# A change to a kernel

A Trainium2 kernel in Tile for eight cores. Each change is traced through the code before it is run; then its result is given, and at the end why.

## The inputs

From the reference program:

~~~python
kernel_name = 'mk_hybrid_d1_jaxref_r8_706317'
~~~

The reference program's inputs, by name, type and shape, before any split over the cores:

~~~text
L0_attn_a_hidden_states: bfloat16 [8, 256, 256]
L0_attn_a_wq: bfloat16 [256, 256]
L0_attn_a_wk: bfloat16 [256, 256]
L0_attn_a_wv: bfloat16 [256, 256]
L0_attn_a_wo: bfloat16 [256, 256]
L0_attn_a_bern_u: bfloat16 [1, 16]
L0_attn_b_wq: bfloat16 [256, 3072]
L0_attn_b_wkv_a: bfloat16 [256, 128]
L0_attn_b_wkv_b: bfloat16 [64, 4096]
L0_attn_b_wo: bfloat16 [2048, 256]
L0_attn_b_kv_norm_scale: bfloat16 [64]
L0_ffn_W_gate: bfloat16 [16, 256]
L0_ffn_W_qkv: bfloat16 [768, 256]
~~~

## The kernel

This version passes the check below. Parts that the changes do not touch are left out, as marked.

~~~python
import ml_dtypes
import numpy as np
from concourse import mybir
F32 = mybir.dt.float32
BF = mybir.dt.bfloat16
H = mybir.dt.float16
U32 = mybir.dt.uint32
ALU = mybir.AluOpType
AX = mybir.AxisListType
AF = mybir.ActivationFunctionType
ALL = ("core_a", "core_b", "hbm")
NEG = -1.0e30
NMM, NSC, NW = 3, 4, 28
def input_shard_spec():
    return {
        "L0_attn_a_hidden_states": (ALL, None, None),
        "L0_attn_b_wq": (None, ALL),
        "L0_attn_b_wkv_b": (None, ALL),
        "L0_attn_b_wo": (ALL, None),
    }
def _consts():
    p = np.arange(128)
# ... lines 23 to 28 left out
    m16 = np.zeros((128, 2, 16), np.float32)
    for hg in range(2):
        m16[p, hg, hg * 8 + p // 16] = 1
    parts["m16"] = m16.reshape(128, 32)
    blkm = np.zeros((128, 256), np.float32)
# ... lines 34 to 36 left out
    rk = np.zeros((128, 128), np.float32)
# ... lines 38 to 64 left out
def kernel(tc, ins, outs):
# ... lines 66 to 73 left out
    with tc.sbuf_pool(name="cst", bufs=1) as cp, tc.sbuf_pool(name="wrk", bufs=2) as wp_, tc.psum_pool(name="ps", bufs=1) as pp:
        lane = [0]
        class Lane:
            def tile(self, shape, dt, name, bufs=2):
                return wp_.tile(shape, dt, name=f"{name}_{lane[0]}", bufs=bufs)
        wp = Lane()
        def ps_mm(dt=F32):
            return pp.tile([128, 512 if dt == F32 else 1024], dt, name="mm", tag="mm", bufs=NMM)
        def ps_sc(dt=F32):
            return pp.tile([128, 512 if dt == F32 else 1024], dt, name="sc", tag="sc", bufs=NSC)
        def ps_o():
            return pp.tile([128, 512], F32, name="po", tag="po", bufs=1)
        mm = nc.tensor.matmul
        V, S, G, T = nc.vector, nc.scalar, nc.gpsimd, nc.tensor
        cb = cp.tile([128, blob.shape[1]], BF, name="cb")
        def C(name):
            o, n = offs[name]
            return cb[:, o:o + n]
        x0 = cp.tile([128, 2, 256], BF, name="x0")
        nc.sync.dma_start(out=x0[:], in_=xin[0].rearrange("(t p) d -> p t d", p=128))
        wraw = {}
        def load_w(name, eng):
            w = ins[name]
            r = w.shape[0] // 128
            t = cp.tile([128, r, 256], BF, name="raw_" + name)
            eng.dma_start(out=t[:], in_=w.rearrange("(t p) d -> p t d", p=128))
            wraw[name] = t
        io = offs["ident"][1]
        nc.scalar.dma_start(out=cb[:, 0:io], in_=cdram[:, 0:io])
        load_w("L0_attn_a_wk", nc.sync)
        load_w("L0_attn_a_wq", nc.scalar)
        neghalf = cp.tile([128, 1], F32, name="neghalf")
        G.memset(neghalf[:], -0.5)
        dumpow = cp.tile([128, 1], F32, name="dumpow")
        wz = cp.tile([128, 256], BF, name="wz")
        V.memset(wz[:], 0.0)
        dummy = cp.tile([128, 1], F32, name="dummy")
        S.activation(out=dummy[:], in_=wz[:, 0:1], func=AF.Exp)
        G.tensor_tensor(out=dumpow[:], in0=dummy[:], in1=neghalf[:], op=ALU.pow)
        tabA = cp.tile([128, 2, 256], F32, name="tabA")
        nc.sync.dma_start(out=tabA[:], in_=tdram[:].rearrange("p (a b) -> p a b", a=2))
        nc.sync.dma_start(out=cb[:, io:n1], in_=cdram[:, io:n1])
        load_w("L0_attn_a_wv", nc.sync)
        vbe = C("vbe").rearrange("p (a b c) -> p a b c", a=4, b=4)
        wqb = cp.tile([128, 2, 384], BF, name="wqb")
        nc.sync.dma_start(out=wqb[:], in_=ins["L0_attn_b_wq"].rearrange("(t p) d -> p t d", p=128))
        wkvb = cp.tile([64, 512], BF, name="wkvb")
        nc.sync.dma_start(out=wkvb[:], in_=ins["L0_attn_b_wkv_b"][:])
        wob = cp.tile([128, 2, 256], BF, name="wob")
        nc.sync.dma_start(out=wob[:], in_=ins["L0_attn_b_wo"].rearrange("(t p) d -> p t d", p=128))
        bu = cp.tile([16, 1], BF, name="bu")
        nc.sync.dma_start(out=bu[:], in_=ins["L0_attn_a_bern_u"].rearrange("o h -> h o"), allow_slow_non_contiguous=True)
        load_w("L0_attn_a_wo", nc.sync)
        load_w("L0_ffn_W_qkv", nc.sync)
        nc.sync.dma_start(out=cb[:, n1:], in_=cdram[:, n1:])
        wg_raw = cp.tile([16, 256], BF, name="wg_raw")
        nc.sync.dma_start(out=wg_raw[:], in_=ins["L0_ffn_W_gate"][:])
        wkvx = cp.tile([128, 2, 192], BF, name="wkvx")
        nc.sync.dma_start(out=wkvx[:, :, 0:128], in_=ins["L0_attn_b_wkv_a"].rearrange("(t p) d -> p t d", p=128))
        scl = cp.tile([128, 64], BF, name="scl")
        nc.sync.dma_start(out=scl[:], in_=ins["L0_attn_b_kv_norm_scale"][:].rearrange("(o d) -> o d", o=1).to_broadcast([128, 64]))
        tabB = cp.tile([128, 3, 256], H, name="tabB")
        nc.sync.dma_start(out=tabB[:], in_=tbdram[:].rearrange("p (a b) -> p a b", a=3))
        ident = C("ident")
        ident32 = cp.tile([128, 128], F32, name="ident32")
        V.tensor_copy(out=ident32[:], in_=ident)
        ident16 = cp.tile([128, 128], H, name="ident16")
        V.tensor_copy(out=ident16[:], in_=ident)
        ident16 = ident16[:]
        def rsqrt(var_ap, eps, scale=None):
            ve = wp.tile([128, 1], F32, name="ve")
            if scale is None:
                V.tensor_scalar(out=ve[:], in0=var_ap, scalar1=eps, scalar2=None, op0=ALU.add)
            else:
                V.tensor_scalar(out=ve[:], in0=var_ap, scalar1=scale, scalar2=eps, op0=ALU.mult, op1=ALU.add)
            rs = wp.tile([128, 1], F32, name="rs", bufs=4)
            G.tensor_tensor(out=rs[:], in0=ve[:], in1=neghalf[:], op=ALU.pow)
            return rs
        def ln_t(x_ap, hi, lo=None, clamp=False):
            st = wp.tile([128, 6], F32, name="bst")
            V.bn_stats(out=st[:], in_=x_ap)
            mv = wp.tile([128, 2], F32, name="bmv")
            V.bn_aggr(out=mv[:], in_=st[:])
            rs = rsqrt(mv[:, 1:2], 1e-5)
            dt = H if lo is None else F32
            h = wp.tile([128, 256], dt, name="hln" if lo is None else "hln32")
            V.tensor_scalar(out=h[:], in0=x_ap, scalar1=mv[:, 0:1], scalar2=rs[:], op0=ALU.subtract, op1=ALU.mult)
            if clamp:
                V.tensor_scalar(out=h[:], in0=h[:], scalar1=-10000.0, scalar2=10000.0, op0=ALU.max, op1=ALU.min)
            tp = ps_mm(dt)
            for i in range(2):
                T.transpose(tp[:, i * 128:i * 128 + 128], h[:, i * 128:i * 128 + 128], ident16 if lo is None else ident32[:])
            src = tp[:, 0:256].rearrange("p (a b) -> p a b", a=2)
            if lo is None:
                V.tensor_copy(out=hi, in_=src)
            else:
                S.copy(out=hi, in_=src)
                V.tensor_tensor(out=lo, in0=src, in1=hi, op=ALU.subtract)
        def transpose_w(raw, nrow, dst, eng):
            for half in range(2):
                for r0 in range(0, nrow, 4):
                    n = min(4, nrow - r0)
                    tp = ps_mm(BF)
                    for r in range(n):
                        T.transpose(tp[:, r * 128:r * 128 + 128], raw[:, r0 + r, half * 128:half * 128 + 128], ident)
                    if eng == "v":
                        V.tensor_copy(out=dst[:, half, r0 * 128:(r0 + n) * 128], in_=tp[:, 0:n * 128])
                    else:
                        S.copy(out=dst[:, half, r0 * 128:(r0 + n) * 128], in_=tp[:, 0:n * 128])
        def rot_cols(dst, src, n, d2, eng):
            s4 = src.rearrange("p a (n d) -> p a n d", n=n)
            d4 = dst.rearrange("p a (n d) -> p a n d", n=n)
            eng.tensor_scalar(out=d4[:, :, :, 0:d2], in0=s4[:, :, :, d2:2 * d2], scalar1=-1.0, scalar2=None, op0=ALU.mult)
            eng.tensor_copy(out=d4[:, :, :, d2:2 * d2], in_=s4[:, :, :, 0:d2])
        wps = ps_o()
        for _ in range(NW):
            mm(wps[:, 0:256], lhsT=wz[:, 0:128], rhs=wz[:], start=True, stop=True)
        hT = cp.tile([128, 2, 256], H, name="hTa")
        hTl = cp.tile([128, 2, 256], H, name="hTal")
        wqT = cp.tile([128, 2, 256], BF, name="wqT")
        wqR = cp.tile([128, 2, 256], BF, name="wqR")
        wkT = cp.tile([128, 2, 256], BF, name="wkT")
        wkR = cp.tile([128, 2, 256], BF, name="wkR")
        wvT = cp.tile([128, 2, 256], BF, name="wvT")
        for t in range(2):
            lane[0] = t
            ln_t(x0[:, t, :], hT[:, :, t * 128:t * 128 + 128], hTl[:, :, t * 128:t * 128 + 128], clamp=True)
        vbd = cp.tile([128, 256], H, name="vbd")
        G.memset(vbd[:], 0.0)
        va_m = cp.tile([128, 16, 17], H, name="va_m")
        va_l = cp.tile([128, 16, 17], H, name="va_l")
        G.memset(va_m[:, :, 16:17], 1.0)
        G.memset(va_l[:, :, 16:17], 0.0)
        vbdl = cp.tile([128, 256], H, name="vbdl")
        G.memset(vbdl[:], 0.0)
        m8t = cp.tile([128, 8, 160], BF, name="m8t")
        G.tensor_copy(out=m8t[:], in_=C("mask8")[:, :, None].to_broadcast([128, 8, 160]))
        m8 = m8t[:]
        lane[0] = 0
        transpose_w(wraw["L0_attn_a_wk"], 2, wkT, "s")
        rot_cols(wkR[:], wkT[:], 16, 8, V)
        lane[0] = 1
        transpose_w(wraw["L0_attn_a_wq"], 2, wqT, "s")
        rot_cols(wqR[:], wqT[:], 16, 8, V)
        lane[0] = 0
        transpose_w(wraw["L0_attn_a_wv"], 2, wvT, "s")
        kr = cp.tile([128, 2, 160], H, name="kr")
        krl = cp.tile([128, 2, 160], H, name="krl")
        qr = cp.tile([128, 2, 256], H, name="qr")
        qrl = cp.tile([128, 2, 256], H, name="qrl")
        kbd = cp.tile([128, 2, 8, 160], H, name="kbd")
        kbe = cp.tile([128, 2, 8, 32], H, name="kbe")
        kbdl = cp.tile([128, 2, 8, 160], H, name="kbdl")
        kbel = cp.tile([128, 2, 8, 32], H, name="kbel")
        for hg in range(2):
            lane[0] = hg
            pk, pq = ps_sc(), ps_sc()
            for ps, ws in ((pk, (wkT, wkR)), (pq, (wqT, wqR))):
                for c, w in enumerate(ws):
                    for half in range(2):
                        for x in (hT, hTl):
                            mm(ps[:, c * 256:c * 256 + 256], lhsT=w[:, half, hg * 128:hg * 128 + 128], rhs=x[:, half, :], start=half == 0 and x is hT, stop=half == 1 and x is hTl)
            ka = wp.tile([128, 2, 160], F32, name="ka", bufs=1)
            qa = wp.tile([128, 2, 256], F32, name="qa", bufs=1)
            s3 = pk[:].rearrange("p (a b) -> p a b", a=2)
            for (a, b, c) in ((0, 128, 128), (128, 153, 0), (153, 160, 0)):
                V.tensor_tensor(out=ka[:, :, a:b], in0=s3[:, :, c:c + b - a], in1=tabA[:, :, c:c + b - a], op=ALU.mult)
            V.tensor_tensor(out=ka[:, 0], in0=ka[:, 0], in1=ka[:, 1], op=ALU.add)
            S.copy(out=kr[:, hg], in_=ka[:, 0])
            V.tensor_tensor(out=qa[:], in0=pq[:].rearrange("p (a b) -> p a b", a=2), in1=tabA[:], op=ALU.mult)
            V.tensor_tensor(out=kbd[:, hg], in0=kr[:, hg, None, :].to_broadcast([128, 8, 160]), in1=m8, op=ALU.mult)
            G.tensor_copy(out=kbe[:, hg], in_=kbd[:, hg, :, 128:160])
            V.tensor_tensor(out=qa[:, 0], in0=qa[:, 0], in1=qa[:, 1], op=ALU.add)
            S.copy(out=qr[:, hg], in_=qa[:, 0])
            (V if hg == 0 else G).tensor_tensor(out=krl[:, hg], in0=ka[:, 0], in1=kr[:, hg], op=ALU.subtract)
            (V if hg == 0 else G).tensor_tensor(out=kbdl[:, hg], in0=krl[:, hg, None, :].to_broadcast([128, 8, 160]), in1=m8, op=ALU.mult)
            G.tensor_copy(out=kbel[:, hg], in_=kbdl[:, hg, :, 128:160])
            G.tensor_tensor(out=qrl[:, hg], in0=qa[:, 0], in1=qr[:, hg], op=ALU.subtract)
        lane[0] = 0
        pv = ps_o()
        for half in range(2):
            for x in (hT, hTl):
                mm(pv[:, 0:256], lhsT=x[:, half, 128:256], rhs=wvT[:, half, :], start=half == 0 and x is hT, stop=False)
        hTe = cp.tile([128, 2, 2, 128], H, name="hTe")
        lane[0] = 1
        pe = ps_sc()
        for half in range(2):
            for i, x in enumerate((hT, hTl)):
                G.tensor_copy(out=hTe[:, i, half].rearrange("p (a b) -> p a b", a=4), in_=x[:, half, None, 0:32].to_broadcast([128, 4, 32]))
                mm(pe[:, 0:256], lhsT=hTe[:, i, half], rhs=wvT[:, half, :], start=half == 0 and i == 0, stop=half == 1 and i == 1)
        for half in range(2):
            for i, x in enumerate((hT, hTl)):
                mm(pe[0:16, 256:512], lhsT=x[:, half, 128:129].to_broadcast([128, 16]), rhs=wvT[:, half, :], start=half == 0 and i == 0, stop=half == 1 and i == 1)
        vb32 = wp.tile([128, 4, 4, 16], F32, name="vb32", bufs=1)
        vbh = cp.tile([128, 4, 4, 17], H, name="vbh")
        vbl = cp.tile([128, 4, 4, 17], H, name="vbl")
        V.tensor_tensor(out=vb32[:], in0=pe[:, 0:256].rearrange("p (a b c) -> p a b c", a=4, b=4), in1=vbe[:, :, :, 0:16], op=ALU.mult)
        G.tensor_copy(out=vbh[:, :, :, 16:17], in_=vbe[:, :, :, 16:17])
        G.memset(vbl[:, :, :, 16:17], 0.0)
        S.copy(out=vbh[:, :, :, 0:16], in_=vb32[:])
        V.tensor_tensor(out=vbl[:, :, :, 0:16], in0=vb32[:], in1=vbh[:, :, :, 0:16], op=ALU.subtract)
        q255 = cp.tile([128, 2, 2, 16], H, name="q255")
        for i, x in enumerate((qr, qrl)):
            V.tensor_tensor(out=q255[:, i], in0=x[:, :, 255:256].to_broadcast([128, 2, 16]), in1=C("m16").rearrange("p (a b) -> p a b", a=2), op=ALU.mult)
        p255 = ps_mm()
        for hg in range(2):
            mm(p255[0:16, 0:160], lhsT=q255[:, 0, hg, :], rhs=kr[:, hg, :], start=hg == 0, stop=False)
            mm(p255[0:16, 0:160], lhsT=q255[:, 1, hg, :], rhs=kr[:, hg, :], start=False, stop=False)
            mm(p255[0:16, 0:160], lhsT=q255[:, 0, hg, :], rhs=krl[:, hg, :], start=False, stop=hg == 1)
        nm255 = cp.tile([16, 1], F32, name="nm255")
        V.tensor_reduce(out=nm255[:], in_=p255[0:16, 0:153], axis=AX.X, op=ALU.max, negate=True)
        nb255 = cp.tile([16, 1], F32, name="nb255")
        V.tensor_scalar(out=nb255[:], in0=nm255[:], scalar1=0.25, scalar2=None, op0=ALU.mult)
        e255 = cp.tile([16, 160], F32, name="e255")
        z255 = cp.tile([16, 1], F32, name="z255")
        S.activation(out=e255[:, 0:153], in_=p255[0:16, 0:153], func=AF.Exp, bias=nb255[:], scale=0.25, accum_out=z255[:])
        sws = cp.tile([16, 4], F32, name="sws")
        V.reduce_sum(out=sws[:, 0:1], in_=e255[:, 1:128], axis=AX.X)
        V.tensor_scalar(out=sws[:, 1:2], in0=z255[:], scalar1=1e-6, scalar2=None, op0=ALU.mult)
        V.scalar_tensor_tensor(out=sws[:, 2:3], in0=sws[:, 0:1], scalar=1.0 / 127.0, in1=sws[:, 1:2], op0=ALU.mult, op1=ALU.add)
        V.reciprocal(out=sws[:, 3:4], in_=sws[:, 2:3])
        pb = cp.tile([16, 2], F32, name="pb")
        V.tensor_scalar(out=pb[:, 0:1], in0=e255[:, 0:1], scalar1=sws[:, 3:4], scalar2=1.0, op0=ALU.mult, op1=ALU.min)
        V.tensor_tensor(out=pb[:, 1:2], in0=pb[:, 0:1], in1=bu[:], op=ALU.is_gt)
        vb255 = wp.tile([16, 256], F32, name="vb255", bufs=1)
        V.scalar_tensor_tensor(out=vb255[:], in0=pe[0:16, 256:512], scalar=pb[:, 1:2], in1=C("blkm")[0:16, :], op0=ALU.mult, op1=ALU.mult)
        V.tensor_copy(out=vbd[0:16, :], in_=vb255[:])
        V.tensor_tensor(out=vbdl[0:16, :], in0=vb255[:], in1=vbd[0:16, :], op=ALU.subtract)
        mm(pv[:, 0:256], lhsT=C("rk"), rhs=vbd[:], start=False, stop=False)
        mm(pv[:, 0:256], lhsT=C("rk"), rhs=vbdl[:], start=False, stop=True)
        pv3 = pv[:, 0:256].rearrange("p (a b) -> p a b", a=16)
        S.copy(out=va_m[:, :, 0:16], in_=pv3)
        V.tensor_tensor(out=va_l[:, :, 0:16], in0=pv3, in1=va_m[:, :, 0:16], op=ALU.subtract)
        woT = cp.tile([128, 2, 256], BF, name="woT")
        x1 = [cp.tile([128, 256], F32, name=f"x1_{t}") for t in range(2)]
        def normalise(po, dt, name):
            o3 = po[:, 0:272].rearrange("p (a b) -> p a b", a=16)
            rec = wp.tile([128, 16], F32, name="rec")
            V.reciprocal(out=rec[:], in_=o3[:, :, 16])
            y = wp.tile([128, 256], dt, name=name)
            V.tensor_tensor(out=y[:].rearrange("p (a b) -> p a b", a=16), in0=o3[:, :, 0:16], in1=rec[:, :, None].to_broadcast([128, 16, 16]), op=ALU.mult)
            return y
        po_a = {}
        nmt_a = {}
        def a_nat(qt, hg):
            lane[0] = qt
            nm = wp.tile([128, 8], BF, name="nmA", bufs=3)
            qs = qr[:, hg, qt * 128:qt * 128 + 128]
            for a, b in ((0, 3), (3, 6), (6, 8)):
                sn = ps_sc()
                n = (b - a) * 153
                mm(sn[:, 0:n], lhsT=qs, rhs=kbd[:, hg, a:b, 0:153], start=True, stop=True)
                V.tensor_reduce(out=nm[:, a:b], in_=sn[:, 0:n].rearrange("p (a b) -> p a b", b=153), axis=AX.X, op=ALU.max, negate=True)
            nme = wp.tile([128, 8, 32], BF, name="nme")
            G.tensor_copy(out=nme[:], in_=nm[:, :, None].to_broadcast([128, 8, 32]))
            nmt_a[qt, hg] = nm, nme
        def a_att(qt, hg):
            lane[0] = qt
            if hg == 0:
                po_a[qt] = ps_o()
            po = po_a[qt]
            nm, nme = nmt_a[qt, hg]
            qs = qr[:, hg, qt * 128:qt * 128 + 128]
            ql = qrl[:, hg, qt * 128:qt * 128 + 128]
            pts = []
            for e in range(2):
                st = ps_sc()
                for i in range(4):
                    j = 4 * e + i
                    o = st[:, i * 128:i * 128 + 128]
                    mm(o, lhsT=kbd[:, hg, j, 0:128], rhs=qs, start=True, stop=False)
                    mm(o, lhsT=kbd[:, hg, j, 0:128], rhs=ql, start=False, stop=False)
                    mm(o, lhsT=kbdl[:, hg, j, 0:128], rhs=qs, start=False, stop=False)
                    mm(o, lhsT=nm[:, j:j + 1].to_broadcast([128, 128]), rhs=ident, start=False, stop=True)
                pt = wp.tile([128, 512], H, name="pt", bufs=5)
                S.activation(out=pt[:], in_=st[:], func=AF.Exp, scale=0.25)
                pts.append(pt)
            ste = ps_sc()
            for e in range(2):
                o = ste[:, e * 128:e * 128 + 128]
                ke = kbe[:, hg, 4 * e:4 * e + 4, :].rearrange("p a b -> p (a b)")
                mm(o, lhsT=ke, rhs=qs, start=True, stop=False)
                mm(o, lhsT=ke, rhs=ql, start=False, stop=False)
                mm(o, lhsT=kbel[:, hg, 4 * e:4 * e + 4, :].rearrange("p a b -> p (a b)"), rhs=qs, start=False, stop=False)
                mm(o, lhsT=nme[:, 4 * e:4 * e + 4, :].rearrange("p a b -> p (a b)"), rhs=ident, start=False, stop=True)
            pte = wp.tile([128, 256], H, name="pte", bufs=3)
            S.activation(out=pte[:], in_=ste[:, 0:256], func=AF.Exp, scale=0.25)
            for e in range(2):
                g = 2 * hg + e
                mm(po[:, g * 68:g * 68 + 68], lhsT=pte[:, e * 128:e * 128 + 128], rhs=vbh[:, g].rearrange("p a b -> p (a b)"), start=True, stop=False, skip_group_check=True)
                mm(po[:, g * 68:g * 68 + 68], lhsT=pte[:, e * 128:e * 128 + 128], rhs=vbl[:, g].rearrange("p a b -> p (a b)"), start=False, stop=False, skip_group_check=True)
                for i in range(4):
                    h = 8 * hg + 4 * e + i
                    mm(po[:, h * 17:h * 17 + 17], lhsT=pts[e][:, i * 128:i * 128 + 128], rhs=va_m[:, h, :], start=False, stop=False, skip_group_check=True)
                    mm(po[:, h * 17:h * 17 + 17], lhsT=pts[e][:, i * 128:i * 128 + 128], rhs=va_l[:, h, :], start=False, stop=i == 3, skip_group_check=True)
        def a_tail(qt):
            lane[0] = qt
            y = normalise(po_a[qt], F32, "ya")
            tp = ps_mm()
            for i in range(2):
                T.transpose(tp[:, i * 128:i * 128 + 128], y[:, i * 128:i * 128 + 128], ident32[:])
            yT = wp.tile([128, 256], H, name="yTa")
            yTl = wp.tile([128, 256], H, name="yTal")
            S.copy(out=yT[:], in_=tp[:, 0:256])
            V.tensor_tensor(out=yTl[:], in0=tp[:, 0:256], in1=yT[:], op=ALU.subtract)
            pw = ps_mm()
            for i in range(2):
                mm(pw[:, 0:256], lhsT=yT[:, i * 128:i * 128 + 128], rhs=woT[:, i, :], start=i == 0, stop=False)
                mm(pw[:, 0:256], lhsT=yTl[:, i * 128:i * 128 + 128], rhs=woT[:, i, :], start=False, stop=i == 1)
            V.tensor_tensor(out=x1[qt][:], in0=pw[:, 0:256], in1=x0[:, qt, :], op=ALU.add)
        wfT = cp.tile([128, 2, 512], BF, name="wfT")
        wq8 = cp.tile([128, 2, 256], BF, name="wq8")
        wgT = cp.tile([128, 2, 16], BF, name="wgT")
        gp = cp.tile([128, 1024], H, name="gp")
        gall = cp.tile([128, 8, 1024], H, name="gall")
        def prep_gather():
            wqn = cp.tile([128, 2, 256], BF, name="wqn")
            for h in range(2):
                tp = ps_mm(BF)
                for half in range(2):
                    T.transpose(tp[:, half * 128:half * 128 + 128], wqb[:, half, h * 192:h * 192 + 128], ident)
                S.copy(out=wqn[:, h, :], in_=tp[:, 0:256])
            wkn = cp.tile([128, 4, 64], BF, name="wkn")
            tp = ps_mm(BF)
            for i in range(4):
                T.transpose(tp[:, i * 64:i * 64 + 64], wkvb[0:64, i * 128:i * 128 + 128], ident[0:64, 0:64])
            S.copy(out=wkn[:].rearrange("p a b -> p (a b)"), in_=tp[:, 0:256])
            wvz = cp.tile([128, 2, 128], BF, name="wvz")
            G.memset(wvz[:], 0.0)
            G.tensor_copy(out=wvz[:, 0, 0:64], in_=wkn[:, 1, :])
            G.tensor_copy(out=wvz[:, 1, 64:128], in_=wkn[:, 3, :])
            pa = ps_mm()
            for half in range(2):
                for h in range(2):
                    c = half * 128 + (1 - h) * 64
                    mm(pa[:, c:c + 64], lhsT=wqn[:, h, half * 128:half * 128 + 128], rhs=wkn[:, 2 * h, :], start=True, stop=True)
            for h in range(2):
                mm(pa[:, 256:512], lhsT=wvz[:, h, :], rhs=wob[:, h, :], start=h == 0, stop=h == 1)
            S.copy(out=gp[:, 0:256], in_=pa[:, 0:256])
            S.copy(out=gp[:, 768:1024], in_=pa[:, 256:512])
            w4 = wqb[:].rearrange("p a (n d) -> p a n d", n=2)
            pe4 = gp[:, 256:512].rearrange("p (a n d) -> p a n d", a=2, n=2)
            ro4 = gp[:, 512:768].rearrange("p (a n d) -> p a n d", a=2, n=2)
            for half in range(2):
                G.tensor_copy(out=pe4[:, half], in_=w4[:, half, :, 128:192])
                G.tensor_copy(out=ro4[:, half, :, 32:64], in_=w4[:, half, :, 128:160])
                G.tensor_scalar(out=ro4[:, half, :, 0:32], in0=w4[:, half, :, 160:192], scalar1=-1.0, scalar2=None, op0=ALU.mult)
            with tc.collective(replica_groups=[list(range(8))], shared_outs=[gall[:]], sems=1) as cc:
                (recv,) = cc.sems
                n = cc.remote_dma_broadcast_einops(gall[:], gp[:], remote_sem=recv, repeat="R p f -> S p R f")
                cc.wait_inc(recv, 16, acquire=[gall[:]])
            G.tensor_scalar(out=wkvx[:, :, 128:160], in0=wkvx[:, :, 96:128], scalar1=-1.0, scalar2=None, op0=ALU.mult)
            G.tensor_copy(out=wkvx[:, :, 160:192], in_=wkvx[:, :, 64:96])
        lane[0] = 1
        prep_gather()
        transpose_w(wraw["L0_attn_a_wo"], 2, woT, "s")
        for half in range(2):
            tp = ps_mm(BF)
            for r in range(2):
                T.transpose(tp[:, r * 128:r * 128 + 128], wraw["L0_ffn_W_qkv"][:, r, half * 128:half * 128 + 128], ident)
            S.copy(out=wq8[:, half, :], in_=tp[:, 0:256])
        transpose_w(wraw["L0_ffn_W_qkv"][:, 2:6, :], 4, wfT, "s")
        tpg = ps_mm(BF)
        for half in range(2):
            T.transpose(tpg[:, half * 16:half * 16 + 16], wg_raw[0:16, half * 128:half * 128 + 128], ident[0:16, 0:16])
        S.copy(out=wgT[:].rearrange("p a b -> p (a b)"), in_=tpg[:, 0:32])
        cneg = C("cneg")
        cn4 = cneg[:, None, :].to_broadcast([128, 4, 128])
        cn2 = cneg[:, None, :].to_broadcast([128, 2, 128])
        def row_max(t, lhs, rhs, per_head, nm_out):
            n, k = (4, 128) if t == 0 else (2, 256)
            for i0 in range(0, 4, n):
                sn = ps_sc()
                if per_head:
                    for i in range(n):
                        mm(sn[:, i * k:i * k + k], lhsT=lhs(i0 + i), rhs=rhs(i0 + i, 1), start=i == 0, stop=False, skip_group_check=True)
                else:
                    mm(sn[:], lhsT=lhs(i0), rhs=rhs(i0, n), start=True, stop=False, skip_group_check=True)
                s3 = sn[:].rearrange("p (a b) -> p a b", a=n)
                mm(s3[:, :, k - 128:k], lhsT=ident, rhs=cn4 if n == 4 else cn2, start=False, stop=True, skip_group_check=True)
                V.tensor_reduce(out=nm_out(i0, n), in_=s3, axis=AX.X, op=ALU.max, negate=True)
        cnT4 = C("cnegT")[:, None, :].to_broadcast([128, 4, 128])
        def exp_t(st, scale):
            pt = wp.tile([128, 512], H, name="pt", bufs=5)
            S.activation(out=pt[:], in_=st[:], func=AF.Exp, scale=scale)
            return pt
        nmp = [cp.tile([128, 4, 32], H, name=f"nmp{t}") for t in range(2)]
        for t in range(2):
            G.memset(nmp[t][:], 0.0)
        def make_ffn(tag):
            kf = cp.tile([128, 4, 256], H, name="kf" + tag)
            nc.sync.dma_start(out=kf[:], in_=kfdram[:].rearrange("p (a b) -> p a b", a=4))
            va = [cp.tile([128, 17], H, name=f"vf{tag}{t}") for t in range(2)]
# ... lines 467 to 469 left out
            def pre(t, xt):
                lane[0] = t
                hf = wp.tile([128, 2, 128], H, name="hf")
                hfl = wp.tile([128, 2, 128], H, name="hfl")
# ... lines 474 to 485 left out
                mx8 = wp.tile([128, 8], F32, name="mx8")
                V.max(out=mx8[:], in_=lg)
                ix8 = wp.tile([128, 8], U32, name="ix8")
                V.max_index(out=ix8[:], in_max=mx8[:], in_values=lg)
                ixf = wp.tile([128, 1], F32, name="ixf")
                V.tensor_copy(out=ixf[:], in_=ix8[:, 0:1])
                ind = wp.tile([128, 256], BF, name="ind")
                V.tensor_scalar(out=ind[:], in0=C("irep"), scalar1=ixf[:], scalar2=None, op0=ALU.is_equal)
                tpi = ps_mm(BF)
                for i in range(2):
                    T.transpose(tpi[:, i * 128:i * 128 + 128], ind[:, i * 128:i * 128 + 128], ident)
                indT = wp.tile([128, 256], BF, name="indT")
                S.copy(out=indT[:], in_=tpi[:, 0:256])
                sel = wp.tile([128, 2, 256], H, name="sel")
                V.tensor_tensor(out=sel[:], in0=pkv[:].rearrange("p (a b) -> p a b", a=2), in1=indT[:, None, :].to_broadcast([128, 2, 256]), op=ALU.mult)
                pq = ps_mm()
                for hg in range(2):
                    for half in range(2):
                        for x in terms:
                            mm(pq[:, hg * 128:hg * 128 + 128], lhsT=wq8[:, half, hg * 128:hg * 128 + 128], rhs=x[:, half, :], start=half == 0 and x is hf, stop=half == 1 and x is terms[-1])
                q4 = wp.tile([128, 2, 2, 128], H, name="q4")
                G.memset(q4[64:128].rearrange("p a b c -> p (a b c)"), 0.0)
                p2 = pq[:, 0:256].rearrange("p (a b) -> p a b", a=2)
                S.copy(out=q4[0:64, :, 0, :], in_=p2[0:64])
                S.copy(out=q4[0:64, :, 1, :], in_=p2[64:128])
                q4 = q4[:].rearrange("p a b c -> p (a b) c")
                pk = ps_mm()
                for hg in range(2):
                    mm(pk[:, 0:128], lhsT=C("msum4"), rhs=sel[:, 0, hg * 128:hg * 128 + 128], start=hg == 0, stop=hg == 1)
                for hg in range(2):
                    mm(pk[:, 128:144], lhsT=sel[:, 1, hg * 128:hg * 128 + 128], rhs=C("msum4")[:, 0:16], start=hg == 0, stop=hg == 1)
                kre = wp.tile([64, 128], H, name="kre")
                S.copy(out=kre[:], in_=pk[0:64, 0:128])
                V.tensor_tensor(out=kf[0:64, :, t * 128:t * 128 + 128], in0=kre[:, None, :].to_broadcast([64, 4, 128]), in1=C("kfm")[0:64].rearrange("p (a b) -> p a b", a=4), op=ALU.mult)
                nmx = wp.tile([128, 1], F32, name="nmx")
                V.tensor_scalar(out=nmx[:], in0=mx8[:, 0:1], scalar1=-1.0, scalar2=None, op0=ALU.mult)
                eg = wp.tile([128, 16], F32, name="eg")
                sg = wp.tile([128, 1], F32, name="sg")
                S.activation(out=eg[:], in_=lg, func=AF.Exp, bias=nmx[:], accum_out=sg[:])
                t1 = wp.tile([128, 1], F32, name="t1")
                V.reciprocal(out=t1[:], in_=sg[:])
                S.activation(out=va[t][:, 0:16], in_=pk[:, 128:144], func=AF.Copy, scale=t1[:])
                state[t] = q4
            def att(t, xt, xo):
                lane[0] = t
                q4 = state[t]
                def nat(g0):
                    for g in (g0, g0 + 1):
                        row_max(t, lambda i: q4[:, g, :], lambda i, n: kf[:, i:i + n, 0:128 * (t + 1)], False, lambda i, n: nmp[t][:, g, i:i + n])
                    tpm = ps_sc()
                    for g in (g0, g0 + 1):
                        mm(tpm[64:96, g * 128:g * 128 + 128], lhsT=nmp[t][:, g, :], rhs=ident16, start=True, stop=True)
                    S.copy(out=q4[64:96, g0:g0 + 2, :].rearrange("p a b -> p (a b)"), in_=tpm[64:96, g0 * 128:g0 * 128 + 256])
                def attend(g0):
                    for j0 in (0, 2):
                        pts = []
# ... lines 542 to 562 left out
        x2 = [cp.tile([128, 256], F32, name=f"x2_{t}") for t in range(2)]
        x3 = [cp.tile([128, 256], F32, name=f"x3_{t}") for t in range(2)]
        fin = [cp.tile([128, 256], BF, name=f"fin_{t}") for t in range(2)]
        kTb = cp.tile([128, 2, 256], H, name="kTb")
        knat = [cp.tile([128, 193], H, name=f"knat{t}") for t in range(2)]
        for t in range(2):
            G.memset(knat[t][:, 192:193], 1.0)
        SB = 192.0 ** -0.5
        bstate = {}
        def bpre(t, xt):
            lane[0] = t
            hb = wp.tile([128, 2, 128], H, name="hb")
# ... lines 575 to 578 left out
            sq = wp.tile([128, 64], F32, name="sq")
            ss = wp.tile([128, 1], F32, name="ss")
# ... lines 581 to 585 left out
            tmp = wp.tile([128, 128], F32, name="tmpk")
# ... lines 587 to 592 left out
            qe = wp.tile([128, 8, 128], H, name="qe", bufs=1)
            qo = wp.tile([128, 8, 128], H, name="qo", bufs=1)
            ctx = [None, None]
            ts = slice(t * 128, t * 128 + 128)
            for p0 in (0, 4):
# ... lines 598 to 603 left out
                pes = wp.tile([128, 4, 128], H, name="pes")
                ros = wp.tile([128, 4, 128], H, name="ros")
# ... lines 606 to 615 left out
        def batt(t, xt, xo):
            lane[0] = t
            qe, qo = bstate[t]
            cT = wp.tile([128, 8, 128], H, name="cT", bufs=1)
            k, n = 128 * (t + 1), 4 if t == 0 else 2
            cxs = {}
            def nat(p0, e):
                qq = (qe, qo)[e]
                pn = wp.tile([128, 4, k], H, name="pn")
                nm = wp.tile([128, 4], F32, name="nmB", bufs=4)
# ... lines 626 to 634 left out
            def attend(p0, e, pn):
# ... lines 636 to 639 left out
                ptb = wp.tile([128, 4, k], H, name="ptb")
# ... lines 641 to 646 left out
                rec = wp.tile([128, 4], F32, name="recb")
                V.reciprocal(out=rec[:], in_=o3[:, :, 64])
                if e == 0:
                    cxs[p0] = wp.tile([128, 4, 2, 64], H, name="cx")
# ... lines 651 to 659 left out
            for u, nxt in zip(units, units[1:] + [None]):
# ... lines 661 to 663 left out
                attend(*u, cur)
            pacc = ps_sc()
            for p in range(8):
                mm(pacc[:, 0:256], lhsT=cT[:, p, :], rhs=gall[:, p, 768:1024], start=p == 0, stop=p == 7)
            V.tensor_tensor(out=xo, in0=pacc[:, 0:256], in1=xt[:], op=ALU.add)
        f2pre, f2att = make_ffn("b")
        every = [cp.tile([128, 8, 256], BF, name=f"every{t}") for t in range(2)]
        def emit(t):
            with tc.collective(replica_groups=[list(range(8))], shared_outs=[every[t][:]], sems=1) as cc:
                (recv,) = cc.sems
                cc.remote_dma_broadcast_einops(every[t][:], fin[t][:], remote_sem=recv, repeat="R p f -> S p R f")
                cc.wait_inc(recv, 16, acquire=[every[t][:]])
            o = out[:, t * 128:t * 128 + 128, :].rearrange("b p d -> p b d")
            nc.sync.dma_start(out=o[0:64], in_=every[t][0:64])
            nc.scalar.dma_start(out=o[64:128], in_=every[t][64:128])
        a_nat(0, 0)
        a_att(0, 0)
        a_nat(0, 1)
        a_att(0, 1)
        a_nat(1, 0)
        a_tail(0)
        f1pre(0, x1[0])
        a_att(1, 0)
        a_nat(1, 1)
        a_att(1, 1)
        a_tail(1)
# ... lines 690 to 703 left out
~~~

## The check

Each version is built for the chip and then run in the instruction-level simulator with its race detector on. The run must end, and the outputs must be finite and agree with the reference within bounds. A version can fail by a data race, a semaphore race, a deadlock, NaN or inf, wrong values, a read of memory that it has not written, or a refusal by the build. The simulator fills memory that was never written with NaN and refuses most reads of bytes that still belong to an earlier tile. Tile gives a tile its slot at its first write; tiles of one tag take their slots in the order in which the code first writes them, while other ready work may be reordered; a deadlock over slots is found when the kernel is built.

## Change 1, to the kernel above

~~~diff
--- before.py
+++ after.py
@@ -104,12 +104,16 @@
         load_w("L0_attn_a_wq", nc.scalar)
         neghalf = cp.tile([128, 1], F32, name="neghalf")
         G.memset(neghalf[:], -0.5)
-        dumpow = cp.tile([128, 1], F32, name="dumpow")
+        dumpow = cp.tile([128, 2], F32, name="dumpow")
+        G.memset(dumpow[:, 0:1], 1.0)
+        G.tensor_tensor(out=dumpow[:, 1:2], in0=dumpow[:, 0:1], in1=neghalf[:], op=ALU.pow)
         wz = cp.tile([128, 256], BF, name="wz")
         V.memset(wz[:], 0.0)
         dummy = cp.tile([128, 1], F32, name="dummy")
         S.activation(out=dummy[:], in_=wz[:, 0:1], func=AF.Exp)
-        G.tensor_tensor(out=dumpow[:], in0=dummy[:], in1=neghalf[:], op=ALU.pow)
+        q4s = [cp.tile([128, 2, 2, 128], H, name=f"q4s{t}") for t in range(2)]
+        for t in range(2):
+            V.memset(q4s[t][64:128].rearrange("p a b c -> p (a b c)"), 0.0)
         tabA = cp.tile([128, 2, 256], F32, name="tabA")
         nc.sync.dma_start(out=tabA[:], in_=tdram[:].rearrange("p (a b) -> p a b", a=2))
         nc.sync.dma_start(out=cb[:, io:n1], in_=cdram[:, io:n1])
@@ -136,10 +140,8 @@
         nc.sync.dma_start(out=tabB[:], in_=tbdram[:].rearrange("p (a b) -> p a b", a=3))
         ident = C("ident")
         ident32 = cp.tile([128, 128], F32, name="ident32")
-        V.tensor_copy(out=ident32[:], in_=ident)
+        S.copy(out=ident32[:], in_=ident)
         ident16 = cp.tile([128, 128], H, name="ident16")
-        V.tensor_copy(out=ident16[:], in_=ident)
-        ident16 = ident16[:]
         def rsqrt(var_ap, eps, scale=None):
             ve = wp.tile([128, 1], F32, name="ve")
             if scale is None:
@@ -169,11 +171,11 @@
             else:
                 S.copy(out=hi, in_=src)
                 V.tensor_tensor(out=lo, in0=src, in1=hi, op=ALU.subtract)
-        def transpose_w(raw, nrow, dst, eng):
+        def transpose_w(raw, nrow, dst, eng, ps=ps_mm):
             for half in range(2):
                 for r0 in range(0, nrow, 4):
                     n = min(4, nrow - r0)
-                    tp = ps_mm(BF)
+                    tp = ps(BF)
                     for r in range(n):
                         T.transpose(tp[:, r * 128:r * 128 + 128], raw[:, r0 + r, half * 128:half * 128 + 128], ident)
                     if eng == "v":
@@ -195,9 +197,17 @@
         wkT = cp.tile([128, 2, 256], BF, name="wkT")
         wkR = cp.tile([128, 2, 256], BF, name="wkR")
         wvT = cp.tile([128, 2, 256], BF, name="wvT")
+        lane[0] = 0
+        transpose_w(wraw["L0_attn_a_wk"], 2, wkT, "s", ps_sc)
+        rot_cols(wkR[:], wkT[:], 16, 8, V)
+        lane[0] = 1
+        transpose_w(wraw["L0_attn_a_wq"], 2, wqT, "s", ps_sc)
+        rot_cols(wqR[:], wqT[:], 16, 8, V)
         for t in range(2):
             lane[0] = t
             ln_t(x0[:, t, :], hT[:, :, t * 128:t * 128 + 128], hTl[:, :, t * 128:t * 128 + 128], clamp=True)
+        G.tensor_copy(out=ident16[:], in_=ident)
+        ident16 = ident16[:]
         vbd = cp.tile([128, 256], H, name="vbd")
         G.memset(vbd[:], 0.0)
         va_m = cp.tile([128, 16, 17], H, name="va_m")
@@ -209,13 +219,6 @@
         m8t = cp.tile([128, 8, 160], BF, name="m8t")
         G.tensor_copy(out=m8t[:], in_=C("mask8")[:, :, None].to_broadcast([128, 8, 160]))
         m8 = m8t[:]
-        lane[0] = 0
-        transpose_w(wraw["L0_attn_a_wk"], 2, wkT, "s")
-        rot_cols(wkR[:], wkT[:], 16, 8, V)
-        lane[0] = 1
-        transpose_w(wraw["L0_attn_a_wq"], 2, wqT, "s")
-        rot_cols(wqR[:], wqT[:], 16, 8, V)
-        lane[0] = 0
         transpose_w(wraw["L0_attn_a_wv"], 2, wvT, "s")
         kr = cp.tile([128, 2, 160], H, name="kr")
         krl = cp.tile([128, 2, 160], H, name="krl")
@@ -225,7 +228,7 @@
         kbe = cp.tile([128, 2, 8, 32], H, name="kbe")
         kbdl = cp.tile([128, 2, 8, 160], H, name="kbdl")
         kbel = cp.tile([128, 2, 8, 32], H, name="kbel")
-        for hg in range(2):
+        def a_proj(hg):
             lane[0] = hg
             pk, pq = ps_sc(), ps_sc()
             for ps, ws in ((pk, (wkT, wkR)), (pq, (wqT, wqR))):
@@ -245,65 +248,66 @@
             G.tensor_copy(out=kbe[:, hg], in_=kbd[:, hg, :, 128:160])
             V.tensor_tensor(out=qa[:, 0], in0=qa[:, 0], in1=qa[:, 1], op=ALU.add)
             S.copy(out=qr[:, hg], in_=qa[:, 0])
+            G.tensor_tensor(out=qrl[:, hg], in0=qa[:, 0], in1=qr[:, hg], op=ALU.subtract)
             (V if hg == 0 else G).tensor_tensor(out=krl[:, hg], in0=ka[:, 0], in1=kr[:, hg], op=ALU.subtract)
             (V if hg == 0 else G).tensor_tensor(out=kbdl[:, hg], in0=krl[:, hg, None, :].to_broadcast([128, 8, 160]), in1=m8, op=ALU.mult)
             G.tensor_copy(out=kbel[:, hg], in_=kbdl[:, hg, :, 128:160])
-            G.tensor_tensor(out=qrl[:, hg], in0=qa[:, 0], in1=qr[:, hg], op=ALU.subtract)
-        lane[0] = 0
-        pv = ps_o()
-        for half in range(2):
-            for x in (hT, hTl):
-                mm(pv[:, 0:256], lhsT=x[:, half, 128:256], rhs=wvT[:, half, :], start=half == 0 and x is hT, stop=False)
-        hTe = cp.tile([128, 2, 2, 128], H, name="hTe")
-        lane[0] = 1
-        pe = ps_sc()
-        for half in range(2):
-            for i, x in enumerate((hT, hTl)):
-                G.tensor_copy(out=hTe[:, i, half].rearrange("p (a b) -> p a b", a=4), in_=x[:, half, None, 0:32].to_broadcast([128, 4, 32]))
-                mm(pe[:, 0:256], lhsT=hTe[:, i, half], rhs=wvT[:, half, :], start=half == 0 and i == 0, stop=half == 1 and i == 1)
-        for half in range(2):
-            for i, x in enumerate((hT, hTl)):
-                mm(pe[0:16, 256:512], lhsT=x[:, half, 128:129].to_broadcast([128, 16]), rhs=wvT[:, half, :], start=half == 0 and i == 0, stop=half == 1 and i == 1)
-        vb32 = wp.tile([128, 4, 4, 16], F32, name="vb32", bufs=1)
         vbh = cp.tile([128, 4, 4, 17], H, name="vbh")
         vbl = cp.tile([128, 4, 4, 17], H, name="vbl")
-        V.tensor_tensor(out=vb32[:], in0=pe[:, 0:256].rearrange("p (a b c) -> p a b c", a=4, b=4), in1=vbe[:, :, :, 0:16], op=ALU.mult)
-        G.tensor_copy(out=vbh[:, :, :, 16:17], in_=vbe[:, :, :, 16:17])
-        G.memset(vbl[:, :, :, 16:17], 0.0)
-        S.copy(out=vbh[:, :, :, 0:16], in_=vb32[:])
-        V.tensor_tensor(out=vbl[:, :, :, 0:16], in0=vb32[:], in1=vbh[:, :, :, 0:16], op=ALU.subtract)
-        q255 = cp.tile([128, 2, 2, 16], H, name="q255")
-        for i, x in enumerate((qr, qrl)):
-            V.tensor_tensor(out=q255[:, i], in0=x[:, :, 255:256].to_broadcast([128, 2, 16]), in1=C("m16").rearrange("p (a b) -> p a b", a=2), op=ALU.mult)
-        p255 = ps_mm()
-        for hg in range(2):
-            mm(p255[0:16, 0:160], lhsT=q255[:, 0, hg, :], rhs=kr[:, hg, :], start=hg == 0, stop=False)
-            mm(p255[0:16, 0:160], lhsT=q255[:, 1, hg, :], rhs=kr[:, hg, :], start=False, stop=False)
-            mm(p255[0:16, 0:160], lhsT=q255[:, 0, hg, :], rhs=krl[:, hg, :], start=False, stop=hg == 1)
-        nm255 = cp.tile([16, 1], F32, name="nm255")
-        V.tensor_reduce(out=nm255[:], in_=p255[0:16, 0:153], axis=AX.X, op=ALU.max, negate=True)
-        nb255 = cp.tile([16, 1], F32, name="nb255")
-        V.tensor_scalar(out=nb255[:], in0=nm255[:], scalar1=0.25, scalar2=None, op0=ALU.mult)
-        e255 = cp.tile([16, 160], F32, name="e255")
-        z255 = cp.tile([16, 1], F32, name="z255")
-        S.activation(out=e255[:, 0:153], in_=p255[0:16, 0:153], func=AF.Exp, bias=nb255[:], scale=0.25, accum_out=z255[:])
-        sws = cp.tile([16, 4], F32, name="sws")
-        V.reduce_sum(out=sws[:, 0:1], in_=e255[:, 1:128], axis=AX.X)
-        V.tensor_scalar(out=sws[:, 1:2], in0=z255[:], scalar1=1e-6, scalar2=None, op0=ALU.mult)
-        V.scalar_tensor_tensor(out=sws[:, 2:3], in0=sws[:, 0:1], scalar=1.0 / 127.0, in1=sws[:, 1:2], op0=ALU.mult, op1=ALU.add)
-        V.reciprocal(out=sws[:, 3:4], in_=sws[:, 2:3])
-        pb = cp.tile([16, 2], F32, name="pb")
-        V.tensor_scalar(out=pb[:, 0:1], in0=e255[:, 0:1], scalar1=sws[:, 3:4], scalar2=1.0, op0=ALU.mult, op1=ALU.min)
-        V.tensor_tensor(out=pb[:, 1:2], in0=pb[:, 0:1], in1=bu[:], op=ALU.is_gt)
-        vb255 = wp.tile([16, 256], F32, name="vb255", bufs=1)
-        V.scalar_tensor_tensor(out=vb255[:], in0=pe[0:16, 256:512], scalar=pb[:, 1:2], in1=C("blkm")[0:16, :], op0=ALU.mult, op1=ALU.mult)
-        V.tensor_copy(out=vbd[0:16, :], in_=vb255[:])
-        V.tensor_tensor(out=vbdl[0:16, :], in0=vb255[:], in1=vbd[0:16, :], op=ALU.subtract)
-        mm(pv[:, 0:256], lhsT=C("rk"), rhs=vbd[:], start=False, stop=False)
-        mm(pv[:, 0:256], lhsT=C("rk"), rhs=vbdl[:], start=False, stop=True)
-        pv3 = pv[:, 0:256].rearrange("p (a b) -> p a b", a=16)
-        S.copy(out=va_m[:, :, 0:16], in_=pv3)
-        V.tensor_tensor(out=va_l[:, :, 0:16], in0=pv3, in1=va_m[:, :, 0:16], op=ALU.subtract)
+        def a_values():
+            lane[0] = 0
+            pv = ps_o()
+            for half in range(2):
+                for x in (hT, hTl):
+                    mm(pv[:, 0:256], lhsT=x[:, half, 128:256], rhs=wvT[:, half, :], start=half == 0 and x is hT, stop=False)
+            hTe = cp.tile([128, 2, 2, 128], H, name="hTe")
+            lane[0] = 1
+            pe = ps_sc()
+            for half in range(2):
+                for i, x in enumerate((hT, hTl)):
+                    G.tensor_copy(out=hTe[:, i, half].rearrange("p (a b) -> p a b", a=4), in_=x[:, half, None, 0:32].to_broadcast([128, 4, 32]))
+                    mm(pe[:, 0:256], lhsT=hTe[:, i, half], rhs=wvT[:, half, :], start=half == 0 and i == 0, stop=half == 1 and i == 1)
+            for half in range(2):
+                for i, x in enumerate((hT, hTl)):
+                    mm(pe[0:16, 256:512], lhsT=x[:, half, 128:129].to_broadcast([128, 16]), rhs=wvT[:, half, :], start=half == 0 and i == 0, stop=half == 1 and i == 1)
+            vb32 = wp.tile([128, 4, 4, 16], F32, name="vb32", bufs=1)
+            V.tensor_tensor(out=vb32[:], in0=pe[:, 0:256].rearrange("p (a b c) -> p a b c", a=4, b=4), in1=vbe[:, :, :, 0:16], op=ALU.mult)
+            G.tensor_copy(out=vbh[:, :, :, 16:17], in_=vbe[:, :, :, 16:17])
+            G.memset(vbl[:, :, :, 16:17], 0.0)
+            S.copy(out=vbh[:, :, :, 0:16], in_=vb32[:])
+            V.tensor_tensor(out=vbl[:, :, :, 0:16], in0=vb32[:], in1=vbh[:, :, :, 0:16], op=ALU.subtract)
+            q255 = cp.tile([128, 2, 2, 16], H, name="q255")
+            for i, x in enumerate((qr, qrl)):
+                V.tensor_tensor(out=q255[:, i], in0=x[:, :, 255:256].to_broadcast([128, 2, 16]), in1=C("m16").rearrange("p (a b) -> p a b", a=2), op=ALU.mult)
+            p255 = ps_mm()
+            for hg in range(2):
+                mm(p255[0:16, 0:160], lhsT=q255[:, 0, hg, :], rhs=kr[:, hg, :], start=hg == 0, stop=False)
+                mm(p255[0:16, 0:160], lhsT=q255[:, 1, hg, :], rhs=kr[:, hg, :], start=False, stop=False)
+                mm(p255[0:16, 0:160], lhsT=q255[:, 0, hg, :], rhs=krl[:, hg, :], start=False, stop=hg == 1)
+            nm255 = cp.tile([16, 1], F32, name="nm255")
+            V.tensor_reduce(out=nm255[:], in_=p255[0:16, 0:153], axis=AX.X, op=ALU.max, negate=True)
+            nb255 = cp.tile([16, 1], F32, name="nb255")
+            V.tensor_scalar(out=nb255[:], in0=nm255[:], scalar1=0.25, scalar2=None, op0=ALU.mult)
+            e255 = cp.tile([16, 160], F32, name="e255")
+            z255 = cp.tile([16, 1], F32, name="z255")
+            S.activation(out=e255[:, 0:153], in_=p255[0:16, 0:153], func=AF.Exp, bias=nb255[:], scale=0.25, accum_out=z255[:])
+            sws = cp.tile([16, 4], F32, name="sws")
+            V.reduce_sum(out=sws[:, 0:1], in_=e255[:, 1:128], axis=AX.X)
+            V.tensor_scalar(out=sws[:, 1:2], in0=z255[:], scalar1=1e-6, scalar2=None, op0=ALU.mult)
+            V.scalar_tensor_tensor(out=sws[:, 2:3], in0=sws[:, 0:1], scalar=1.0 / 127.0, in1=sws[:, 1:2], op0=ALU.mult, op1=ALU.add)
+            V.reciprocal(out=sws[:, 3:4], in_=sws[:, 2:3])
+            pb = cp.tile([16, 2], F32, name="pb")
+            V.tensor_scalar(out=pb[:, 0:1], in0=e255[:, 0:1], scalar1=sws[:, 3:4], scalar2=1.0, op0=ALU.mult, op1=ALU.min)
+            V.tensor_tensor(out=pb[:, 1:2], in0=pb[:, 0:1], in1=bu[:], op=ALU.is_gt)
+            vb255 = wp.tile([16, 256], F32, name="vb255", bufs=1)
+            V.scalar_tensor_tensor(out=vb255[:], in0=pe[0:16, 256:512], scalar=pb[:, 1:2], in1=C("blkm")[0:16, :], op0=ALU.mult, op1=ALU.mult)
+            V.tensor_copy(out=vbd[0:16, :], in_=vb255[:])
+            V.tensor_tensor(out=vbdl[0:16, :], in0=vb255[:], in1=vbd[0:16, :], op=ALU.subtract)
+            mm(pv[:, 0:256], lhsT=C("rk"), rhs=vbd[:], start=False, stop=False)
+            mm(pv[:, 0:256], lhsT=C("rk"), rhs=vbdl[:], start=False, stop=True)
+            pv3 = pv[:, 0:256].rearrange("p (a b) -> p a b", a=16)
+            S.copy(out=va_m[:, :, 0:16], in_=pv3)
+            V.tensor_tensor(out=va_l[:, :, 0:16], in0=pv3, in1=va_m[:, :, 0:16], op=ALU.subtract)
         woT = cp.tile([128, 2, 256], BF, name="woT")
         x1 = [cp.tile([128, 256], F32, name=f"x1_{t}") for t in range(2)]
         def normalise(po, dt, name):
@@ -424,19 +428,20 @@
                 cc.wait_inc(recv, 16, acquire=[gall[:]])
             G.tensor_scalar(out=wkvx[:, :, 128:160], in0=wkvx[:, :, 96:128], scalar1=-1.0, scalar2=None, op0=ALU.mult)
             G.tensor_copy(out=wkvx[:, :, 160:192], in_=wkvx[:, :, 64:96])
-        lane[0] = 1
-        prep_gather()
-        transpose_w(wraw["L0_attn_a_wo"], 2, woT, "s")
-        for half in range(2):
-            tp = ps_mm(BF)
-            for r in range(2):
-                T.transpose(tp[:, r * 128:r * 128 + 128], wraw["L0_ffn_W_qkv"][:, r, half * 128:half * 128 + 128], ident)
-            S.copy(out=wq8[:, half, :], in_=tp[:, 0:256])
-        transpose_w(wraw["L0_ffn_W_qkv"][:, 2:6, :], 4, wfT, "s")
-        tpg = ps_mm(BF)
-        for half in range(2):
-            T.transpose(tpg[:, half * 16:half * 16 + 16], wg_raw[0:16, half * 128:half * 128 + 128], ident[0:16, 0:16])
-        S.copy(out=wgT[:].rearrange("p a b -> p (a b)"), in_=tpg[:, 0:32])
+        def a_out_weights():
+            transpose_w(wraw["L0_attn_a_wo"], 2, woT, "s")
+        def f_weights():
+            lane[0] = 1
+            for half in range(2):
+                tp = ps_mm(BF)
+                for r in range(2):
+                    T.transpose(tp[:, r * 128:r * 128 + 128], wraw["L0_ffn_W_qkv"][:, r, half * 128:half * 128 + 128], ident)
+                S.copy(out=wq8[:, half, :], in_=tp[:, 0:256])
+            transpose_w(wraw["L0_ffn_W_qkv"][:, 2:6, :], 4, wfT, "s")
+            tpg = ps_mm(BF)
+            for half in range(2):
+                T.transpose(tpg[:, half * 16:half * 16 + 16], wg_raw[0:16, half * 128:half * 128 + 128], ident[0:16, 0:16])
+            S.copy(out=wgT[:].rearrange("p a b -> p (a b)"), in_=tpg[:, 0:32])
         cneg = C("cneg")
         cn4 = cneg[:, None, :].to_broadcast([128, 4, 128])
         cn2 = cneg[:, None, :].to_broadcast([128, 2, 128])
@@ -503,8 +508,7 @@
                     for half in range(2):
                         for x in terms:
                             mm(pq[:, hg * 128:hg * 128 + 128], lhsT=wq8[:, half, hg * 128:hg * 128 + 128], rhs=x[:, half, :], start=half == 0 and x is hf, stop=half == 1 and x is terms[-1])
-                q4 = wp.tile([128, 2, 2, 128], H, name="q4")
-                G.memset(q4[64:128].rearrange("p a b c -> p (a b c)"), 0.0)
+                q4 = q4s[t]
                 p2 = pq[:, 0:256].rearrange("p (a b) -> p a b", a=2)
                 S.copy(out=q4[0:64, :, 0, :], in_=p2[0:64])
                 S.copy(out=q4[0:64, :, 1, :], in_=p2[64:128])
@@ -676,10 +680,17 @@
             o = out[:, t * 128:t * 128 + 128, :].rearrange("b p d -> p b d")
             nc.sync.dma_start(out=o[0:64], in_=every[t][0:64])
             nc.scalar.dma_start(out=o[64:128], in_=every[t][64:128])
+        a_proj(0)
         a_nat(0, 0)
+        a_proj(1)
+        a_values()
+        a_nat(0, 1)
         a_att(0, 0)
-        a_nat(0, 1)
+        a_out_weights()
         a_att(0, 1)
+        f_weights()
+        lane[0] = 1
+        prep_gather()
         a_nat(1, 0)
         a_tail(0)
         f1pre(0, x1[0])
~~~

### Trace

1. The hunks, in diff order.
 - `dumpow` becomes [128, 2]; its pow reads its own column instead of `dummy`.
 - New `q4s[t]`, two [128,2,2,128] fp16 tiles in `cst`; rows 64:128 are zeroed once on the Vector engine.
 - `ident32` is copied by ScalarE; `ident16` is copied by GpSimd, after the two `ln_t` calls.
 - `transpose_w` takes a PSUM allocator; the wk and wq transposes move before `ln_t` and use tag "sc".
 - The projection loop becomes `a_proj(hg)`; the value path becomes `a_values()`; `qrl` is issued earlier.
 - `a_out_weights`, `f_weights` and `prep_gather` are called from the schedule.
 - In `pre`, `q4 = q4s[t]` replaces a fresh tile and its memset.
 - The schedule is now proj 0, nat(0,0), proj 1, values, nat(0,1), att(0,0), out weights, att(0,1), f_weights, gather, nat(1,0), tail(0).

2. `dumpow`: is column 0 written before it is read? `G.memset(dumpow[:, 0:1], 1.0)` precedes the pow, and `neghalf` is filled above it. Consecutive Pool instructions are not a barrier between cores, but each core reads only its own partitions here, and Tile adds the semaphore. `dummy` loses its only reader, which removes a wait and nothing else. Legal and initialised.

3. `ident16`: does anything read it before the GpSimd copy? `ln_t` uses `ident16 if lo is None else ident32[:]`. The two early calls pass `hTl` as lo, so they take `ident32[:]`, written by `S.copy` earlier. Later users run after `ident16 = ident16[:]`, and the closure sees that rebinding. Both copies stay in SBUF. No unwritten read.

4. Early transposes: `ps(BF)` with `ps_sc` gives [128,1024] bf16, 2 KiB, one bank. Totals are 3 mm + 4 sc + 1 po = 8 banks, unchanged. Four sc tiles are used (wk half 0 and 1, wq half 0 and 1), each freed by its `S.copy` into `wkT` or `wqT`. `rot_cols` then reads those. `wraw` for both was loaded above, and `ident` lies in the first constant DMA.

5. Could slots deadlock in the new order?
 - Tag po: `wps`, then `pv` in `a_values`, freed by the `va_m` and `va_l` reads; then `po_a[0]` in `a_att(0, 0)`, freed by `normalise` in `a_tail(0)`, printed before `a_att(1, 0)`.
 - Tag sc: `a_proj(0)` takes two, `a_nat(0,0)` three in turn, `a_proj(1)` two, then `pe`. `pe` waits only for p255, which is in tag mm, and for work already issued. Then come three for `a_nat(0,1)`.
 - Tag mm: p255, the weight transposes and `pa` are each evacuated by a copy, a reduction or an activation in the same helper.
 - `nmA_0` has 3 buffers and two live; `nme_0` has 2 and exactly two, (0,0) and (0,1), both read by later `a_att` calls.
 No cycle appears.

6. Are moved reads after their writes? `a_nat(0,0)` reads `qr[:, 0]` and `kbd[:, 0]`, both from `a_proj(0)`. `a_values` reads column 255 of both `hg` values and comes after `a_proj(1)`. `vbh` and `vbl` stay at kernel scope, so `a_att` finds them. `woT` precedes `a_tail(0)`; `wq8`, `wfT` and `wgT` precede `f1pre`; `gall` is filled before the B layer uses it. The collective keeps its semaphore and `acquire=[gall[:]]`. These close.

7. Space: `q4s` adds 2 x 1024 bytes per partition, while the wrk `q4` (2 lanes x 2 buffers x 1024) goes. Space shrinks.

8. `q4s`: is one zeroing enough? `f2pre, f2att = make_ffn("b")` is a second instance, and `f1pre` belongs to a first. Both take the same `q4s[t]`. `pre` rewrites only `q4[0:64]`. The printed `nat` then writes `S.copy(out=q4[64:96, g0:g0 + 2, :]..., in_=tpm[64:96, ...])`, the negated row maxima. Formerly `G.memset(q4[64:128]..., 0.0)` cleared those rows in every `pre`; now nothing printed clears them between the layers. Tile orders the accesses, so there is no race, and the bytes are written, so no unwritten read. The contents differ.

9. Does the stale part reach arithmetic? In `nat`, `row_max` uses `lambda i: q4[:, g, :]`, all 128 partitions, against `kf[:, i:i + n, ...]`, also 128 partitions. Rows 64:128 of `kf` come from `kfdram`, whose fill is left out. The maxima put into row 64+i for head i serve a purpose only if `kf` has a one there in block i. On that reading, in the first FFN the rows are zero and sn = s1, so n1 = -max(s1). In the second, sn = s2 + n1 and the new value is n2 = -max(s2) - n1. The copy overwrites rows 64:96 with n2.

10. Does softmax forgive it? The exponent becomes scale*(s2 - max(s2) + max(s1)), instead of at most 0. Division by the ones column would cancel a constant per row, so modest logits give the right answer. But `exp_t` writes `pt` in fp16, whose limit of 65504 is reached near exponent 11.1. If scale*max(s1) exceeds that, `pt` is inf and normalising gives inf/inf. If max(s1) is strongly negative, which a row with one visible key allows, all weights underflow and the reciprocal sees zero. Both give NaN or inf.

11. How large are the logits? The input draw is not printed. The code spends heavily on per-row maxima, and on hi and lo splits of the LayerNorm output and of layer A's q and k, which fits large scores, where the shift is fatal. With scores of order one it would survive. The trips for t=0 and t=1 behave alike; the first layer is right in both.

12. Weighing: the schedule moves, slots and operands close. The one fault is the lost zeroing at the second FFN, on every schedule: its row maxima include the first layer's. Its effect is a shift by the first layer's maximum, harmless when small and non-finite in fp16 when large. The forecast is NaN or inf in the second FFN's attention; a pass through shift invariance is the main alternative, with precision loss behind it.

Verdict before the run: it produces NaN or inf (chance of passing: 30 in 100).

### Result

The version produced NaN or inf.

~~~text
concourse.bass_interp.WorkerFailure: Worker process crashed during simulation: 1 (exit code 1), 2 (exit code 1), 3 (exit code 1), 4 (exit code 1), 5 (exit code 1), 6 (exit code 1), 7 (exit code 1), 8 (exit code 1)
Worker 1 raised bass_rust.NonfiniteError: the PE array's copy of I-1928's weights has 235 nonfinite elements, 1.434326171875%
(The other workers' errors are in this exception's `raised`, and on stderr.)
~~~

## Trying a fix

Steps 8 to 10 found it. The 235 nonfinite elements, 1.434326171875% of 128 x 128, fit one `pt` block as stationary operand; that I-1928 is such a matmul is likely. Each FFN instance needs its own zeroed `q4s`, which also keeps the memsets out of `pre`.

~~~diff
--- before.py
+++ after.py
@@ -112,7 +112,4 @@
         dummy = cp.tile([128, 1], F32, name="dummy")
         S.activation(out=dummy[:], in_=wz[:, 0:1], func=AF.Exp)
-        q4s = [cp.tile([128, 2, 2, 128], H, name=f"q4s{t}") for t in range(2)]
-        for t in range(2):
-            V.memset(q4s[t][64:128].rearrange("p a b c -> p (a b c)"), 0.0)
         tabA = cp.tile([128, 2, 256], F32, name="tabA")
         nc.sync.dma_start(out=tabA[:], in_=tdram[:].rearrange("p (a b) -> p a b", a=2))
@@ -470,4 +467,7 @@
             nc.sync.dma_start(out=kf[:], in_=kfdram[:].rearrange("p (a b) -> p a b", a=4))
             va = [cp.tile([128, 17], H, name=f"vf{tag}{t}") for t in range(2)]
+            q4s = [cp.tile([128, 2, 2, 128], H, name=f"q4s{tag}{t}") for t in range(2)]
+            for t in range(2):
+                V.memset(q4s[t][64:128].rearrange("p a b c -> p (a b c)"), 0.0)
             for t in range(2):
                 G.memset(va[t][:, 16:17], 1.0)
~~~

The second FFN now takes its row maxima over rows 64:128 that still hold zero, as the first does, so its exponents stay near or below zero. Four tiles of 1024 bytes per partition equal the old two lanes of two buffers. The remaining risks are a left-out use of `q4s`, a repeated tag in the left-out `make_ffn` call, and a fault in the moved schedule that the stop at I-1928 hid; all look small. Chance of passing: 90 in 100.

The patched version passed the check.

The run confirms that an own zeroed `q4s` for each FFN instance cures the fault: the check passes, though the patched version was not run on a chip. It does not show which matmul I-1928 was; the try called that likely. Given up is the sharing of two tiles by both layers; the zeroing still stays out of `pre`. No other printed place needs mending. The moved schedule passed as a whole; no hunk of it was tested alone.

## Why change 1 failed

A tile that several layers share keeps what the last one wrote. Zeroing it once holds only for a caller that finds no later write into the zeroed rows. Before the change each `pre` took its own `q4` tile and zeroed its rows 64:128, so no maxima of an earlier layer could be in them.

On a chip the same stale values, written and ordered, would enter the same arithmetic, so this is real harm and not only a checker's objection (not run).

The trace in hindsight. The forecast was right. Step 8 decided it, by asking whether one zeroing suffices when two layers share `q4s[t]`; steps 9 and 10 carried it to fp16 overflow. Step 9 rested on the left-out `kf` fill, step 10's exponent and reciprocal on left-out lines, and step 11's logit sizes were a guess. The failing run shows that the shift was not harmless. It does not say whether the elements were inf or NaN, and step 10's underflow branch stays untested. The moved schedule also stands in the patched version, which passed, as steps 3 to 6 expected.

To carry over. When a per-call tile and its memset become a persistent tile zeroed once, list every later write into the zeroed rows and check whether a second caller, here a second layer, reads them before they are cleared.
